# A change to a kernel

A Trainium2 kernel in raw Bass. Each change is traced through the code before it is run; then its result is given, and at the end why.

## The inputs

From the reference program:

~~~python
kernel_name = 'mk_gnn_resnorm_d4_gnn_r32_8f9b25'
~~~

The reference program's inputs, by name, type and shape:

~~~text
x: float32 [50000, 128]
src: int32 [25000]
dst: int32 [25000]
edge_attr_16: float32 [25000, 16]
L0_gnn_W_neigh: float32 [256, 128]
L0_gnn_b_neigh: float32 [128]
L1_gnn_W1: float32 [128, 128]
L1_gnn_W2: float32 [128, 128]
L2_gnn_Wl: float32 [512, 128]
L2_gnn_bl: float32 [512]
L2_gnn_Wr: float32 [512, 128]
L2_gnn_br: float32 [512]
L2_gnn_We: float32 [512, 16]
L2_gnn_att: float32 [4, 128]
L2_gnn_conv_bias: float32 [128]
L2_gnn_g1: float32 [128]
L2_gnn_beta1: float32 [128]
L2_gnn_W1: float32 [256, 128]
L2_gnn_b1: float32 [256]
L2_gnn_W2: float32 [128, 256]
L2_gnn_b2: float32 [128]
L2_gnn_g2: float32 [128]
L2_gnn_beta2: float32 [128]
L3_gnn_W1: float32 [128, 128]
L3_gnn_att_src1: float32 [2, 64]
L3_gnn_att_dst1: float32 [2, 64]
L3_gnn_b1: float32 [128]
L3_gnn_Wsk1: float32 [128, 128]
L3_gnn_bsk1: float32 [128]
L3_gnn_W2: float32 [128, 128]
L3_gnn_att_src2: float32 [2, 64]
L3_gnn_att_dst2: float32 [2, 64]
L3_gnn_b2: float32 [128]
L3_gnn_Wsk2: float32 [128, 128]
L3_gnn_bsk2: float32 [128]
~~~

## The kernel

This version passes the check below. Parts that the changes do not touch are left out, as marked.

~~~python
from contextlib import ExitStack
import numpy as np
import concourse.bass as bass
from concourse import mybir
F32, I32, F16, BF16, U16 = mybir.dt.float32, mybir.dt.int32, mybir.dt.float16, mybir.dt.bfloat16, mybir.dt.uint16
ALU, ACT, AX = mybir.AluOpType, mybir.ActivationFunctionType, mybir.AxisListType
P = 128
D = 128
NODES, EDGES = 50000, 25000
GB = 4
BLOCK = P * GB
SLOT = 6
NB = -(-NODES // BLOCK)
NPAD = NB * BLOCK
GC, SLOTS = 7, 4
TURN = GC * SLOTS
J = TURN * -(-EDGES // (P * TURN))
EPAD = P * J
TURNS = J // TURN
ROW = D + 4
HEADS, HD = 4, 4 * D
ATT_IN = 16
WD = 2 + ATT_IN
WS = 2
LOW = 256
HIGH = NPAD // LOW
# ... lines 27 to 29 left out
TILE = 2 * P
TILES = NPAD // TILE
RING, HOTS = 8, 3
BANK_BIT, ROW_BITS, HALF_WORDS = 28, 15, 4
STEPB = 6
WORDS = STEPB + 2
STEPS = -(-(TILES + J - 1) // (HOTS * STEPB)) * HOTS * STEPB
BATCHES = STEPS // STEPB
EQ = EPAD // TILE
EV, FED = 4, 20
SLICE, SLICES_IN = 6, 4
STEP_BLOCKS = [(b, min(P, STEPS - b)) for b in range(0, STEPS, P)]
# ... lines 42 to 58 left out
    def sb(self, name, shape, dt=F32):
        return self.stack.enter_context(self.nc.sbuf_tensor(f"{self.name}_{name}", shape, dt))
    def ps(self, name, shape, dt=F32):
        return self.stack.enter_context(self.nc.psum_tensor(f"{self.name}_{name}", shape, dt))
    def sem(self, name):
        s = self.nc.alloc_semaphore(f"{self.name}_{name}")
        self.sems.append(s)
        return s
# ... lines 67 to 73 left out
class Slots(list):
    base, order = 0, False
def slot_sems(ph, name, slots=SLOT):
    sems = Slots(ph.sem(f"{name}{s}") for s in range(slots))
    if name in ph.freed_names:
        sems.base = 1
        ph.freed.append(sems)
    return sems
def order_sem(ph, name, per_turn=1):
# ... lines 83 to 85 left out
        sems.base = SLOT * per_turn
        ph.freed.append(sems)
    return sems
def done(engine, sems, turn, s, per_turn=1):
# ... lines 90 to 93 left out
def free(engine, sems, turn, s, per_turn=1):
# ... lines 95 to 100 left out
def bank_free(engine, sems, turn, s, per_turn=1, banks=1):
# ... lines 102 to 111 left out
def constants(nc, keep, stack):
    def sb(name, shape, dt=F32):
        return stack.enter_context(nc.sbuf_tensor(name, shape, dt))
    keep.ident, keep.ones = sb("ident", [P, P]), sb("ones", [P, P])
    keep.ident_h, keep.ones_h = sb("ident_h", [P, P], F16), sb("ones_h", [P, P], F16)
    keep.tri_h, keep.iota_h = sb("tri_h", [P, P], F16), sb("iota_h", [P, LOW], F16)
    keep.ones_b, keep.ident_b = sb("ones_b", [P, P], BF16), sb("ident_b", [P, P], BF16)
    keep.eps, keep.minus_half, keep.minus_one = (sb(n, [P, GB]) for n in ("eps", "minus_half", "minus_one"))
    keep.node_of, keep.from_one, keep.chunk_no = sb("node_of", [P, TILE]), sb("from_one", [P, STEPS]), sb("chunk_no", [P, 2])
    keep.node_no = sb("node_no", [P, 2])
    with Phase(nc, "const") as ph:
# ... lines 123 to 125 left out
        with nc.Block() as block:
            @block.gpsimd
            def _(pool):
# ... lines 129 to 136 left out
                pool.affine_select(out=keep.ident[:, :], in_=keep.ident[:, :], compare_op=ALU.not_equal, fill=1.0,
                                   base=0, pattern=[[-1, P]], channel_multiplier=1).then_inc(shaped, 1)
                pool.affine_select(out=keep.tri_h[:, :], in_=keep.ones_h[:, :], compare_op=ALU.is_gt, fill=0.0,
                                   base=0, pattern=[[1, P]], channel_multiplier=-1).then_inc(shaped, 1)
# ... lines 141 to 155 left out
def sort_pass(nc, keep, name, words, digits, high, load, target):
    with Phase(nc, name, freed="written") as ph:
        pay = ph.sb("pay", [P, J, words])
        dig = ph.sb("dig", [P, J])
        key_i = ph.sb("key_i", [P, J], I32)
        onehot = ph.sb("onehot", [P, SLOTS, GC, digits], F16)
        digs = ph.sb("digs", [P, SLOTS, GC])
        place = ph.sb("place", [P, SLOTS, GC])
        place_i = ph.sb("place_i", [P, SLOTS, GC], I32)
        pay_s = ph.sb("pay_s", [P, SLOTS, GC, words])
        junk = ph.sb("junk", [P, 4, digits])
        hist = ph.sb("hist", [P, digits], F16)
        zero_h = ph.sb("zero_h", [P, P], F16)
        one_row = ph.sb("one_row", [P, digits])
        upto = ph.sb("upto", [P, digits])
        base = ph.sb("base", [P, digits])
        banks = ph.ps("banks", [P, 8, 512])
        hist_ps, total_ps, before_ps = (banks[:, i, :] for i in range(3))
        run_ps = [banks[:, 3 + q, :] for q in range(4)]
        loaded, digit_ready = ph.sem("loaded"), ph.sem("digit_ready")
        chain = ph.sem("chain")
        digs_ready, hot_ready, hot_used = ph.sem("digs_ready"), ph.sem("hot_ready"), ph.sem("hot_used")
        hist_done, hist_read = ph.sem("hist_done"), ph.sem("hist_read")
        sums_done, base_ready = ph.sem("sums_done"), ph.sem("base_ready")
        digs2_ready, hot2_ready = ph.sem("digs2_ready"), ph.sem("hot2_ready")
        run_ready, ranked = ph.sem("run_ready"), ph.sem("ranked")
        placed, go = ph.sem("placed"), ph.sem("go")
        scattered, written = slot_sems(ph, "scattered", SLOTS), slot_sems(ph, "written", SLOTS)
        with nc.Block() as block:
# ... lines 185 to 192 left out
            def _(dve):
# ... lines 194 to 207 left out
                def hot(turn, s, copied, made):
                    dve.tensor_copy(digs[:, s, :], dig[:, bass.ds(turn * TURN + s * GC, GC)]).then_inc(copied, 1)
                    dve.wait_ge(copied, turn * SLOTS + s + 1)
                    for k in range(GC):
                        ins = dve.tensor_scalar(onehot[:, s, k, :], keep.iota_h[:, 0:digits], digs[:, s, k:k + 1],
                                                None, ALU.is_equal)
                    ins.then_inc(made, 1)
# ... lines 215 to 227 left out
                with dve.Fori(0, TURNS) as turn:
                    for s in range(SLOTS):
# ... lines 230 to 239 left out
                        dve.tensor_copy(pay_s[:, s, :, :], pay[:, bass.ds(turn * TURN + s * GC, GC), :]).then_inc(placed, 1)
            @block.tensor
            def _(pe):
                pe.wait_ge(digit_ready, 1)
                pe.matmul(hist_ps[:, 0:digits], zero_h[:, :], keep.iota_h[:, 0:digits], start=True, stop=False,
                          skip_group_check=True)
                with pe.Fori(0, TURNS) as turn:
                    for s in range(SLOTS):
# ... lines 248 to 251 left out
                        ins.then_inc(hot_used, 1)
                pe.matmul(hist_ps[:, 0:digits], zero_h[:, :], keep.iota_h[:, 0:digits], start=False, stop=True,
                          skip_group_check=True).then_inc(hist_done, 1)
                pe.wait_ge(hist_read, 1)
                pe.matmul(total_ps[:, 0:digits], keep.ones_h[:, :], hist[:, :], start=True, stop=True)
                pe.matmul(before_ps[:, 0:digits], keep.tri_h[:, :], hist[:, :], start=True, stop=True).then_inc(sums_done, 1)
                pe.wait_ge(base_ready, 1)
                for q in range(4):
                    pe.matmul(run_ps[q][:, 0:digits], keep.ident[:, :], base[:, :], start=True, stop=False,
                              skip_group_check=True)
                with pe.Fori(0, TURNS) as turn:
                    for c in range(TURN):
                        if c % GC == 1:
                            pe.wait_ge(hot2_ready, turn * SLOTS + c // GC + 1)
                        pe.wait_ge(ranked, turn * TURN + c + 1)
# ... lines 267 to 270 left out
                        ins.then_inc(run_ready, 1)
            @block.gpsimd
            def _(pool):
                with pool.Fori(0, TURNS) as turn:
                    for s in range(SLOTS):
                        pool.wait_ge(placed, turn * (2 * SLOTS) + 2 * s + 2)
                        pool.sem_inc(go, 1)
                        for k in range(GC):
                            pool.indirect_dma_start(
                                out=target, out_offset=bass.IndirectOffsetOnAxis(ap=place_i[:, s, k:k + 1], axis=0),
                                in_=pay_s[:, s, k, :], in_offset=None).then_inc(scattered[s], 16)
                for s in range(SLOTS):
                    done(pool, scattered, TURNS - 1, s, 16 * GC)
def load_edges(nc, src, dst, attr):
    def load(block, ph, pay, loaded):
        ends = ph.sb("ends", [P, 2, J], I32)
        ends_in = ph.sem("ends_in")
        n = 16 if attr is not None else 0
        @block.sync
        def _(sp):
            keys = (dst, src) if attr is not None else (src, dst)
            for i, a in enumerate(keys):
                sp.dma_start(ends[:, i, :], a.rearrange("(p j) -> p j", p=P)).then_inc(ends_in, 16)
            if attr is not None:
                sp.dma_start(pay[:, :, 2:2 + ATT_IN], attr.rearrange("(p j) a -> p j a", p=P)).then_inc(loaded, 16)
        @block.gpsimd
        def _(pool):
            pool.wait_ge(ends_in, 32)
            pool.tensor_copy(pay[:, :, 0], ends[:, 0, :]).then_inc(loaded, 1)
            pool.tensor_copy(pay[:, :, 1], ends[:, 1, :]).then_inc(loaded, 1)
        return n + 2
    return load
def load_sorted(rows):
    def load(block, ph, pay, loaded):
        @block.sync
        def _(sp):
            sp.dma_start(pay[:, :, :], rows.rearrange("(p j) w -> p j w", p=P)).then_inc(loaded, 16)
        return 16
    return load
def linked(engine, sem):
    n = [0]
    def link(ins):
        n[0] += 1
        ins.then_inc(sem, 1)
        engine.wait_ge(sem, n[0])
    return link
class Edges:
    pass
def edge_tables(nc, keep, name, rows, words, stack, full):
    e = Edges()
    def sb(n, shape, dt=F32):
        return stack.enter_context(nc.sbuf_tensor(f"{name}_{n}", shape, dt))
# ... lines 323 to 328 left out
        e.key_i = sb("key_i", [P, J], I32)
# ... lines 330 to 333 left out
        e.same = [sb(f"same{t}", [P, 2, P]) for t in range(2)]
# ... lines 335 to 338 left out
    def lay_out(block, more, banks):
        ph = more.enter_context(Phase(nc, name + "t"))
        pay, key = ph.sb("pay", [P, J, words]), ph.sb("key", [P, J])
        after, before = ph.sb("after", [P, 1]), ph.sb("before", [P, 1])
# ... lines 343 to 347 left out
        loaded, chain, preset = ph.sem("loaded"), ph.sem("chain"), ph.sem("preset")
# ... lines 349 to 351 left out
        def _(act):
            act.dma_start(pay[:, :, :], view).then_inc(loaded, 16)
# ... lines 354 to 357 left out
        def _(dve):
# ... lines 359 to 390 left out
            dve.tensor_scalar(diag[:, 0, :], keep.ident[:, :], last, None, ALU.mult).then_inc(diag_ready, 1)
            dve.tensor_scalar(diag[:, 1, :], keep.ident[:, :], first, None, ALU.mult).then_inc(diag_ready, 1)
# ... lines 393 to 403 left out
        def _(pe):
            pe.wait_ge(diag_ready, 2)
            pe.matmul(spread[:, :, :], keep.ones[:, :], diag[:, :, :], start=True, stop=True).then_inc(spread_done, 1)
# ... lines 407 to 440 left out
def reduce_memory(ph, heads):
    run, diag = ph.sb("run", [P, heads, J]), ph.sb("diag", [P, 2, heads, P])
    cand, whole, ends = ph.sb("cand", [P, heads, 2, P]), ph.sb("whole", [P, heads]), ph.sb("ends", [P, 2, heads])
    spread_ps = [ph.ps(f"spread_ps{t}", [P, 512]) for t in range(2)]
    return run, diag, cand, whole, ends, spread_ps, ph.sem("diag_ready"), ph.sem("spread_done")
class Places:
    def __init__(self, engine, sem, first):
        self.engine, self.sem, self.first, self.n = engine, sem, first, 0
# ... lines 449 to 452 left out
    def wait(self, place):
        self.engine.wait_ge(self.sem, self.first + place)
# ... lines 455 to 464 left out
def attention_sum(nc, keep, name, e, agg, rows, weight, tail):
    groups = J // GC
    with Phase(nc, name) as ph:
# ... lines 468 to 472 left out
        with nc.Block() as block:
# ... lines 474 to 490 left out
            def _(dve):
                dve.memset(fixed[:, :], 0.0).then_inc(cleared, 1)
                dve.tensor_copy(rows[:, :, D:ROW], tail[:, :, :].rearrange("p w j -> p j w")).then_inc(tailed, 1)
                for g in range(groups):
# ... lines 495 to 507 left out
                    dve.sem_inc(summed, 1)
# ... lines 509 to 515 left out
def edge_sum(nc, keep, name, e, agg, prepare):
    out_width = agg.shape[1]
    with Phase(nc, name, freed="written") as ph:
# ... lines 519 to 522 left out
        scattered, written = slot_sems(ph, "scattered", SLOTS), slot_sems(ph, "written", SLOTS)
        step, summed = ph.sem("step"), ph.sem("summed")
        carried, fix_in, fix_done, fix_out = ph.sem("carried"), ph.sem("fix_in"), ph.sem("fix_done"), ph.sem("fix_out")
        with nc.Block() as block:
# ... lines 527 to 534 left out
            def _(pool):
                bound = pool.to_reg(NPAD - 1)
                pool.wait_ge(cleared, 2)
                for g in range(J // GC):
                    pool.wait_ge(summed, g + 1)
                    for k in range(GC):
                        c = g * GC + k
                        pool.indirect_dma_start(out=agg, out_offset=bass.IndirectOffsetOnAxis(ap=e.put_i[:, c:c + 1], axis=0),
                                                in_=msg[:, g % SLOTS, k, 0:out_width], in_offset=None, bounds_check=bound,
                                                oob_is_err=False).then_inc(scattered[g % SLOTS], 16)
# ... lines 545 to 548 left out
            def _(dve):
# ... lines 550 to 553 left out
                for turn in range(TURNS):
                    count = Places(dve, step, turn * per_turn)
                    for s in range(SLOTS):
# ... lines 557 to 566 left out
                        dve.sem_inc(summed, 1)
# ... lines 568 to 572 left out
            def _(pe):
                pe.wait_ge(summed, TURNS * SLOTS)
                pe.matmul(carry_ps[:, 0:D], e.carry[:, :], msg[:, SLOTS - 1, GC - 1, 0:D], start=True, stop=True)\
                    .then_inc(carried, 1)
def walk_tables(nc, keep, name, rows, words, stack, kept=None, krel_rows=None):
# ... lines 578 to 581 left out
    def sb(n, shape, dt=F32):
        return (stack if kept is None else kept).enter_context(nc.sbuf_tensor(f"{name}_{n}", shape, dt))
    e.other_i, e.krel = sb("other_i", [P, J], I32), sb("krel", [P, STEPS])
    e.table, e.close = sb("table", [1, BATCHES, WORDS], I32), sb("close", [1, TILES], I32)
    def lay_out(ph, block, banks, banks_free):
        pay, key_i = ph.sb("pay", [EQ, TILE, words]), ph.sb("key_i", [EQ, TILE], I32)
        high_i, low_i = ph.sb("high_i", [EQ, TILE], I32), ph.sb("low_i", [EQ, TILE], I32)
        high, low = ph.sb("high", [EQ, TILE], BF16), ph.sb("low", [EQ, TILE], BF16)
        first, starts, seen = ph.sb("first", [EQ, 2]), ph.sb("starts", [EQ, 2]), ph.sb("seen", [EQ, 2])
# ... lines 591 to 597 left out
        loaded, chain, marked, counted = ph.sem("loaded"), ph.sem("chain"), ph.sem("marked"), ph.sem("counted")
# ... lines 599 to 605 left out
        def load(engine):
            engine.dma_start(pay[:, :, :], rows.rearrange("(q r) w -> q r w", q=EQ)).then_inc(loaded, 16)
# ... lines 608 to 627 left out
        def _(dve):
# ... lines 629 to 642 left out
            link(dve.tensor_scalar(low_i[:, :], key_i[:, :], LOW - 1, None, ALU.bitwise_and))
# ... lines 644 to 646 left out
            for h in range(2):
                dve.tensor_scalar(chosen[:, h, :], begun_ps[0:EQ, 0:STEPS], keep.chunk_no[0:EQ, h:h + 1], None, ALU.is_equal)\
                    .then_inc(picked, 1)
            link(dve.tensor_tensor(tile_off[:, :], begun_ps[:, 0:STEPS], keep.from_one[:, :], ALU.subtract))
            if krel_rows is not None:
                link(dve.tensor_scalar(tile_no[:, :], tile_off[0:EQ, :], -1.0, 1.0, ALU.mult, ALU.add))
                for h in range(2):
                    dve.tensor_scalar(e.tile_hot[:, h, :], tile_no[:, :], keep.chunk_no[0:EQ, h:h + 1], None, ALU.is_equal)
# ... lines 655 to 658 left out
            link(dve.tensor_scalar(four_i[:, :, :], chunk_i[:, :, :], 2, None, ALU.logical_shift_right))
# ... lines 660 to 668 left out
            dve.sem_inc(related, 1)
        @block.tensor
        def _(pe):
            banks_free(pe)
            pe.wait_ge(loaded, 16)
            for h in range(2):
                ins = pe.transpose(other_ps[:, h, 0:EQ], pay[:, h * P:(h + 1) * P, 1], keep.ident[0:EQ, 0:EQ])
# ... lines 676 to 683 left out
            for of, to in ((high, high_ps), (low, low_ps)):
                for h in range(2):
                    ins = pe.matmul(to[:, 0:STEPS], of[:, h * P:(h + 1) * P], chosen[:, h, :], start=h == 0, stop=h == 1)
            ins.then_inc(keyed, 1)
            if krel_rows is not None:
                for b, (first, n) in enumerate(STEP_BLOCKS):
                    for h in range(2):
                        ins = pe.matmul(step_ps[0:n, b, h * EQ:(h + 1) * EQ], chosen[:, h, first:first + n],
                                        keep.ident_b[0:EQ, 0:EQ], start=True, stop=True)
                ins.then_inc(step_turned, 1)
                pe.wait_ge(related, 1)
                for b, (first, n) in enumerate(STEP_BLOCKS):
                    ins = pe.transpose(krel_ps[0:n, b, :], e.krel[:, first:first + n], keep.ident[:, :])
                ins.then_inc(krel_turned, 1)
    if krel_rows is not None:
        return e, lambda block, more, banks, banks_free: lay_out(more.enter_context(Phase(nc, name + "w")), block, banks, banks_free)
    with Phase(nc, name + "w") as ph:
        banks = ph.ps("banks", [P, 8, 512])
        with nc.Block() as block:
            lay_out(ph, block, banks, lambda pe: None)
# ... lines 704 to 731 stand in the diff
                sp.dma_start(ends[:, i, :], a.rearrange("(p j) -> p j", p=P)).then_inc(ends_in, 16)
        @block.scalar
        def _(act):
            act.wait_ge(ends_in, 16 * WS)
            for i in range(WS):
# ... lines 737 to 831 stand in the diff
        hot = ph.sb("hot", [P, HOTS, STEPB, TILE])
        ev = ph.sb("ev", [P, EV, 2, width])
        bank = ph.ps("bank", [P, RING * 512])
        got = [ph.sem(f"got{n}") for n in range(7)]
        ready, hot_ready, steps_done = ph.sem("ready"), ph.sem("hot_ready"), ph.sem("steps_done")
        begun, taken, cleared = ph.sem("begun"), ph.sem("taken"), ph.sem("cleared")
        stored = [ph.sem(f"stored{k}") for k in range(EV)]
        start.memory(ph)
        with nc.Block() as block:
            if by_source is not None:
                by_source.rank(nc, keep, ph, block, bank[:, :].rearrange("p (b w) -> p b w", b=RING))
            @block.gpsimd
            def _(pool):
                def landed(g):
                    pool.wait_ge(got[g % 7], 64 * (g // 7 + 1))
                    pool.sem_inc(ready, 1)
                for g in range(J // 4):
                    for c in range(4 * g, 4 * g + 4):
                        pool.indirect_dma_start(out=rows[:, c, 0:fetched], out_offset=None, in_=table,
                                                in_offset=bass.IndirectOffsetOnAxis(ap=e.other_i[:, c:c + 1], axis=0))\
# ... lines 852 to 856 left out
                if by_source is not None:
                    by_source.scatter_early(pool)
            @block.vector
            def _(dve):
                start.prepare(dve, rows)
                with dve.Fori(0, BATCHES // HOTS) as turn:
                    for s in range(HOTS):
                        dve.wait_ge(steps_done, turn * (HOTS * STEPB) + (s + 1) * STEPB)
                        for k in range(STEPB):
                            ins = dve.tensor_scalar(hot[:, s, k, :], keep.node_of[:, :],
                                                    e.krel[:, bass.ds(turn * (HOTS * STEPB) + s * STEPB + k, 1)], None, ALU.is_equal)
                        ins.then_inc(hot_ready, 1)
            @block.tensor
            def _(pe):
                for k in range(RING):
                    ins = pe.matmul(bank[:, k * 512:k * 512 + 2 * width], keep.ident_h[:, :],
                                    keep.iota_h[:, 0:1].broadcast_to([P, 2 * width]), start=True, stop=True)
                ins.then_inc(cleared, 1)
                flat, flat_rows = e.table[:, :, :].rearrange("o b w -> o (b w)"), rows[:, :, :].rearrange("p j w -> p (j w)")
                with pe.Fori(0, BATCHES // HOTS) as turn:
                    for s in range(HOTS):
                        why = "walk_tables counts steps, chunks and tiles"
                        word = []
                        for part in range(0, WORDS, HALF_WORDS):
                            word += nc.values_load_multi_w_load_instructions(
                                flat[0:1, bass.ds(turn * (HOTS * WORDS) + s * WORDS + part, HALF_WORDS)],
# ... lines 883 to 887 left out
                        for k in range(STEPB):
                            row = nc.s_assert_within(word[k] % (1 << ROW_BITS), 0, (J - 1) * ROW, skip_runtime_bounds_check_because=why)
                            to = nc.s_assert_within(word[k] >> (BANK_BIT - 9), 0, (RING - 1) * 512, skip_runtime_bounds_check_because=why)
                            for h in range(2):
                                ins = pe.matmul(bank[:, bass.ds(to + h * width, summed)], hot[:, s, k, h * P:(h + 1) * P],
# ... lines 893 to 895 left out
            def _(act):
                def tile_bank(k):
                    return bank[:, k % RING * 512:k % RING * 512 + 2 * width].rearrange("p (h d) -> p h d", h=2)
                for k in range(EV):
                    act.sem_inc(stored[k], 16)
                act.sem_inc(taken, 1)
# ... lines 902 to 904 left out
                act.sem_inc(steps_done, HOTS * STEPB)
# ... lines 906 to 954 left out
        self.loaded = [ph.sem(f"loaded{n}") for n in range(FED)]
# ... lines 956 to 977 left out
class PrepareGatv2:
    steps = (HEADS - 1) * GC
    def __init__(self, keep, xt, wl, bl_parts, alpha):
        self.keep, self.xt, self.wl, self.bl_parts, self.alpha = keep, xt, wl, bl_parts, alpha
    def start(self, block, ph, msg, cleared, written):
        xg, alpha_s = ph.sb("xg", [P, 2, GC, P]), ph.sb("alpha_s", [P, 2, GC])
        self.xl_ps = [ph.ps(f"xl_ps{q}", [P, HD]) for q in range(GC)]
        copied, staged = ph.sem("copied"), ph.sem("alpha_staged")
        self.xl_ready, self.used, self.first_head = ph.sem("xl_ready"), ph.sem("used"), ph.sem("first_head")
        @block.scalar
        def _(act):
            def copy(turn, c):
                if c % GC == 0:
                    s = c // GC
                    after(act, self.xl_ready, turn, c, GC + 1, TURN)
                    act.activation(xg[:, s % 2].rearrange("p k n -> p (k n)"),
                                   self.xt[:, bass.ds((turn * TURN + c) * P, GC * P)], ACT.Copy).then_inc(copied, 1)
# ... lines 995 to 1008 left out
        def _(pe):
            def product(turn, c):
                s, k = c // GC, c % GC
                if k == 0:
                    pe.wait_ge(copied, turn * SLOTS + s + 1)
# ... lines 1014 to 1018 left out
    def __call__(self, dve, turn, s, msg, count, add_before):
# ... lines 1020 to 1029 left out
        for k in range(0, GC, 2):
# ... lines 1031 to 1037 left out
            dve.sem_inc(self.used, len(pair))
# ... lines 1039 to 1041 left out
def after(engine, sem, turn, place, lag, per_turn):
# ... lines 1043 to 1047 left out
        self.engine, self.sem, self.first, self.per_turn, self.n = engine, sem, turn * per_turn, per_turn, 0
# ... lines 1049 to 1065 left out
def norm_sums(dve, aside, r, stats, mv, done):
    for g in range(GB):
        ins = dve.bn_stats(stats[:, g, :], r[:, g, :])
    aside(ins)
    aside.wait()
    dve.sem_inc(aside.sem, 1)
    aside.n += 1
    for g in range(GB):
        ins = dve.bn_aggr(mv[:, g, :], stats[:, g, :])
# ... lines 1075 to 1091 left out
        ins = act.activation(out[:, g, 0:D], r[:, g, :], ACT.Identity, bias=shift[:, g:g + 1], scale=rstd[:, g:g + 1])
# ... lines 1093 to 1095 left out
        ins = dve.tensor_scalar(out[:, g, 0:D], r[:, g, :], mv[:, g, 0:1], rstd[:, g:g + 1], ALU.subtract, ALU.mult)
# ... lines 1097 to 1102 left out
def pipeline(engine, *stages, per_turn=SLOT, total=NB, written_out=False):
    most = max(lag for lag, _ in stages)
    first = most // per_turn + 1
# ... lines 1106 to 1110 left out
    for turn in range(first):
        steps(turn, True)
    if written_out:
        for turn in range(first, total // per_turn):
# ... lines 1115 to 1118 left out
    for turn in range(total // per_turn, -(-(total + most) // per_turn)):
        steps(turn, True)
def node_sage(nc, keep, x_turned, agg, w, bias, y1, by_source):
    with Phase(nc, "n0", freed="turned added stored y_ready x1_ready sums_ready meaned inverted") as ph:
# ... lines 1123 to 1135 left out
        chain, parts_split, parts_in = ph.sem("chain"), ph.sem("parts_split"), ph.sem("parts_in")
# ... lines 1137 to 1144 left out
        sorted_in = [ph.sem(f"sorted_in{n}") for n in range(8)]
        with nc.Block() as block:
            @block.sync
            def _(sp):
                sp.dma_start(wa[:, :], w[0:D, :]).then_inc(weights, 16)
                sp.dma_start(wb[:, :], w[D:2 * D, :]).then_inc(weights, 16)
                sp.dma_start(b[:, :], bias.unsqueeze(0)).then_inc(weights, 16)
# ... lines 1152 to 1157 left out
                    sp.dma_start(ag[:, s], block_rows(agg, turn, s)).then_inc(ag_in[s], 16)
                    sp.wait_ge(y_ready[s], used)
                    sp.dma_start(xt[:, s], block_turned(x_turned, turn, s)).then_inc(x_in[s], 16)
                every_block(sp, load)
            @block.gpsimd
            def _(pool):
                pool.wait_ge(cleared, 2)
                def degree(turn, s):
                    st = Steps(pool, pool_step, turn * SLOT + s, 1)
                    done(pool, ag_in, turn, s, 16)
                    free(pool, sums_ready, turn, s)
                    free(pool, meaned, turn, s)
                    free(pool, added, turn, s)
                    pool.tensor_tensor(q[:, s, 0, :], ag[:, s, :, D], keep.ones[:, 0:GB], ALU.add).then_inc(counted[s], 1)
                    done(pool, counted, turn, s)
                    st(pool.tensor_tensor(part[:, s, :], q[:, s, 0, :], ninths[:, :], ALU.mult))
                    st.wait()
                    pool.tensor_tensor(part[:, s, :], part[:, s, :], keep.ones[:, 0:GB], ALU.add).then_inc(mixed[s], 1)
                def factor(turn, s):
                    done(pool, mixed, turn, s)
# ... lines 1178 to 1190 stand in the diff
                pe.wait_ge(parts_in, 16 * 3 * GB)
                def turn_over(turn, s):
                    done(pe, meaned, turn, s)
                    bank_free(pe, moved, turn, s, 1, BANKS)
                    for g in range(GB):
                        ins = pe.transpose(at_ps[s % BANKS][:, g, :], ag[:, s, g, 0:D], keep.ident[:, :])
                    ins.then_inc(turned[s], 1)
                def product(turn, s):
                    done(pe, x_in, turn, s, 16)
                    done(pe, moved, turn, s)
                    bank_free(pe, x1_ready, turn, s, 1, YBANKS)
                    pe.matmul(y_ps[s % YBANKS][:, :, :], keep.ones_b[0:3, :], bias_parts[:, :, :], start=True, stop=False, skip_group_check=True)
                    for g in range(GB):
                        pe.matmul(y_ps[s % YBANKS][:, g, :], xt[:, s, g, :], wa[:, :], start=False, stop=False, skip_group_check=True)
                        ins = pe.matmul(y_ps[s % YBANKS][:, g, :], at[:, s, g, :], wb[:, :], start=False, stop=g == GB - 1,
                                        skip_group_check=True)
                    ins.then_inc(y_ready[s], 1)
                pipeline(pe, (2, turn_over), (3, product))
            @block.scalar
            def _(act):
# ... lines 1211 to 1234 left out
            def _(dve):
# ... lines 1236 to 1238 left out
                link = linked(dve, chain)
                dve.wait_ge(weights, 48)
                link(dve.tensor_tensor(wa[:, :], wa[:, :], keep.ident[:, :], ALU.add))
                split_bf16(dve, link, b[:, :], b_rest[:, :], [p[:, :] for p in bias_part])
                dve.sem_inc(parts_split, 1)
                dve.sem_inc(w_ready, 1)
                def sums(turn, s):
# ... lines 1246 to 1251 left out
                    dve.sem_inc(steps, 1)
# ... lines 1253 to 1276 left out
def node_gcn(nc, keep, y1, agg, w, beta, x2, beside):
    with Phase(nc, "n1", freed="xp_ready turned y_ready sums_ready stored out_ready") as ph:
# ... lines 1279 to 1287 left out
        weights, chain, w_ready, w_turned, w_made = (ph.sem(n) for n in ("weights", "chain", "w_ready", "w_turned", "w_made"))
# ... lines 1289 to 1293 left out
        with nc.Block() as block:
# ... lines 1295 to 1317 left out
            def _(pe):
                pe.wait_ge(w_ready, 1)
                pe.transpose(t_ps[0][:, 0, :], w1[:, :], keep.ident[:, :]).then_inc(w_turned, 1)
# ... lines 1321 to 1329 left out
                def product(turn, s):
# ... lines 1331 to 1333 left out
                    for g in range(GB):
                        ins = pe.matmul(y_ps[s % YBANKS][:, g, :], xt[:, s, g, :], wm[:, :], start=False, stop=g == GB - 1,
                                        skip_group_check=True)
# ... lines 1337 to 1356 left out
            def _(dve):
# ... lines 1358 to 1362 left out
                dve.sem_inc(w_ready, 1)
                dve.wait_ge(w_turned, 1)
                link(dve.tensor_copy(mix_t[:, :], t_ps[0][:, 0, :]))
                dve.sem_inc(w_ready, 1)
# ... lines 1367 to 1376 left out
                def sums(turn, s):
# ... lines 1378 to 1384 left out
                    dve.sem_inc(steps, 1)
# ... lines 1386 to 1399 left out
ATT_PARTS = ((0, 0), (0, 1), (0, 2), (1, 0), (1, 1), (2, 0))
PARTS_IN = len(ATT_PARTS) * ATT_IN + 3
def gatv2_weights(nc, keep, stack, w, edges, att):
    g = Keep()
    def sb(name, shape, dt=F32):
        return stack.enter_context(nc.sbuf_tensor(f"gat2_{name}", shape, dt))
    g.wl, g.wr, g.att = sb("wl", [P, HD]), sb("wr", [P, HD]), sb("att", [P, HD])
    g.edge, g.bl_parts = sb("edge", [PARTS_IN, HD], BF16), sb("bl_parts", [3, HD], BF16)
    def lay_out(block, more):
        ph = more.enter_context(Phase(nc, "g2w"))
# ... lines 1410 to 1413 left out
        loaded, chain, summed, edge_in, spread = (ph.sem("loaded"), ph.sem("chain"), ph.sem("summed"), ph.sem("edge_in"),
                                                 ph.sem("spread"))
        @block.sync
        def _(sp):
            sp.dma_start(both[0:1, 0, :], w["bl"].unsqueeze(0)).then_inc(loaded, 16)
            sp.dma_start(both[0:1, 1, :], w["br"].unsqueeze(0)).then_inc(loaded, 16)
            sp.dma_start(we[:, :], w["We"]).then_inc(loaded, 16)
            sp.dma_start(conv[:, :], w["conv_bias"].unsqueeze(0)).then_inc(loaded, 16)
# ... lines 1422 to 1425 left out
        def rest():
# ... lines 1427 to 1438 left out
            def _(dve):
# ... lines 1440 to 1447 left out
                dve.sem_inc(summed, 1)
        return rest
    return g, lay_out
def gatv2_logits(nc, keep, e, g, x, xt, logits, conv_bias, agg):
    with Phase(nc, "lg", freed="turned") as ph:
# ... lines 1453 to 1458 left out
        junk = ph.sb("junk", [P, 2, HD])
# ... lines 1460 to 1469 left out
        with nc.Block() as block:
            @block.sync
            def _(sp):
# ... lines 1473 to 1478 left out
                sp.wait_ge(begun, 16 * NB)
# ... lines 1480 to 1510 left out
            def _(act):
                ph.free_slots(act)
                def move(turn, c):
                    s, k, q = c // GC, c % GC, c % 2
                    act.wait_ge(turned[s], turn * GC + k + 1 + turned.base)
# ... lines 1516 to 1518 left out
                    act.activation(xt[:, bass.ds((turn * TURN + c) * P, P)], tr_ps[q][:, 0, :], ACT.Copy).then_inc(kept, 1)
# ... lines 1520 to 1525 left out
            def _(dve):
                ones = len(ATT_PARTS) * ATT_IN
                dve.memset(parts[:, :, :, ones:PARTS_IN], 1.0).then_inc(parts_ready, 1)
                def split(turn, c):
# ... lines 1530 to 1534 left out
                    dve.wait_ge(turned[(s - 2) % SLOTS], (turn + (s - 2) // SLOTS + 1) * GC + turned.base)
# ... lines 1536 to 1549 left out
                def score(turn, c):
# ... lines 1551 to 1559 left out
                    if k == GC - 1:
                        dve.wait_ge(scored, turn * TURN + c + 1)
                        dve.tensor_copy(logits[:, :, bass.ds(turn * TURN + s * GC, GC)], sums[:, s % 2]).then_inc(grouped, 1)
                pipeline(dve, (0, split), (5, leaky), (6, score), per_turn=TURN, total=J)
SLOPE = 0.2
def softmax(nc, keep, e, heads, logits, out, name, make_logits=None, top=None, total=None):
    with Phase(nc, name) as ph:
        mem = reduce_memory(ph, heads)
        red = ph.sb("red", [P, heads, J])
        chain, ready, done = ph.sem("chain"), ph.sem("ready"), ph.sem("done")
        top = top if top is not None else red[:, :, :]
        with nc.Block() as block:
            @block.vector
            def _(dve):
# ... lines 1574 to 1578 left out
                dve.sem_inc(ready, 1)
# ... lines 1580 to 1602 left out
def gat_edges(nc, keep, name, e, on_dst, krel_rows, h, a_nodes, a_edges, agg):
    with ExitStack() as stack:
        def sb(n, shape):
            return stack.enter_context(nc.sbuf_tensor(f"{name}_{n}", shape, F32))
        rows, a_dst = sb("rows", [P, J, ROW]), sb("a_dst", [P, GAT_HEADS, J])
        with Phase(nc, name + "g") as ph:
# ... lines 1609 to 1611 left out
            hot = ph.sb("hot", [P, 2, 2, SLICE * P], BF16)
            found, turned = ph.sb("found", [P, GAT_HEADS, STEPS]), ph.sb("turned", [P, GAT_HEADS, len(STEP_BLOCKS), P])
            ordered = ph.sb("ordered", [EQ, GAT_HEADS, 2, P])
            banks = ph.ps("banks", [P, 8, 512])
            got = [ph.sem(f"got{n}") for n in range(7)]
            loaded, node_ready, split, parts_ready = (ph.sem(n) for n in ("loaded", "node_ready", "split", "parts_ready"))
            krel_in, hot_ready, hot_used = [ph.sem(f"krel_in{n}") for n in range(SLICES_IN)], ph.sem("hot_ready"), ph.sem("hot_used")
# ... lines 1619 to 1739 left out
def node_gatv2(nc, keep, x2, agg, w, gat, x3, h3, a3):
    with Phase(nc, "n2", freed="y_ready h_out h_ready turned3 x3_out turned1 x3_ready residual f_ready") as ph:
# ... lines 1742 to 1758 left out
        weights, chain, w_ready, folded = ph.sem("weights"), ph.sem("chain"), ph.sem("w_ready"), ph.sem("folded")
# ... lines 1760 to 1769 left out
        with nc.Block() as block, nc.allow_non_contiguous_dma(reason="the FFN's first bias, a column for each half"):
# ... lines 1771 to 1871 left out
            def _(pe):
# ... lines 1873 to 1878 left out
                def ffn2(turn, s):
                    done(pe, gelued, turn, s, 2)
                    bank_free(pe, normed2, turn, s, 1, BANKS)
                    pe.matmul(y_ps[s % BANKS][:, :, :], keep.ones_b[0:3, :], bias_parts[:, :, :], start=True, stop=False,
                              skip_group_check=True)
                    for g in range(GB):
                        pe.matmul(y_ps[s % BANKS][:, g, :], xt1[:, s, g, :], g1_diag[:, :], start=False, stop=False,
                                  skip_group_check=True)
# ... lines 1887 to 1953 left out
        self.total, self.share = ph.sb("total", [P, SLOT, GB, GAT_HEADS]), ph.sb("share", [P, 2, SLOT, GB, GAT_HEADS])
# ... lines 1955 to 2012 left out
def node_gat(nc, keep, x3, h3, agg, one, two, s2, h2, a2):
    with Phase(nc, "n3", freed="h_out product_ready r_ready share_ready exps_ready u_ready s_out turned added") as ph:
# ... lines 2015 to 2023 left out
        weights, chain, w_ready = ph.sem("weights"), ph.sem("chain"), ph.sem("w_ready")
# ... lines 2025 to 2028 left out
        with nc.Block() as block, nc.allow_non_contiguous_dma(reason="two biases, a float on each partition"):
# ... lines 2030 to 2056 left out
            def _(dve):
# ... lines 2058 to 2064 left out
                def total(turn, s):
# ... lines 2066 to 2074 left out
            def _(pe):
# ... lines 2076 to 2082 left out
                def residual(turn, s):
# ... lines 2084 to 2087 left out
                    for g in range(GB):
                        ins = pe.matmul(r_ps[:, g, :], a.u[:, s, 0, g, :], keep.ident[:, :], start=False, stop=g == GB - 1,
                                        skip_group_check=True)
# ... lines 2091 to 2131 left out
def edge_shares(nc, keep, name, e, on_dst, krel_rows, h, a_nodes, values_edges, shares_edges, rows, share):
# ... lines 2133 to 2136 left out
    with ExitStack() as stack:
        vals = stack.enter_context(nc.sbuf_tensor(f"{name}_vals", [P, values, J], F32))
        with Phase(nc, name + "g") as ph:
# ... lines 2140 to 2142 left out
            hot = ph.sb("hot", [P, 2, 2, SLICE * P], BF16)
            found, turned = ph.sb("found", [P, values, STEPS]), ph.sb("turned", [P, values, len(STEP_BLOCKS), P])
            ordered = ph.sb("ordered", [EQ, values, 2, P])
            banks = ph.ps("banks", [P, 8, 512])
# ... lines 2147 to 2269 left out
            chain, ready, raised = ph.sem("chain"), ph.sem("ready"), ph.sem("raised")
# ... lines 2271 to 2326 left out
def upto(engine, sem, turn, s, lag=0, per_block=1):
# ... lines 2328 to 2336 left out
        hot = ph.sb("hot", [P, HOTS, STEPB, TILE])
# ... lines 2338 to 2475 left out
        total_ps = ph.ps("total_ps", [P, 1])
        pay, raw, ends = ph.sb("pay", [P, J, WD]), ph.sb("raw", [P, J, ATT_IN]), ph.sb("ends", [P, J], I32)
        attr_in, ends_in, laid, stored = (ph.sem(n) for n in ("attr_in", "ends_in", "laid", "stored"))
        loaded, chain, counted, summed, preset = (ph.sem(n) for n in ("loaded", "chain", "counted", "summed", "preset"))
# ... lines 2480 to 2527 left out
        keep = Keep()
# ... lines 2529 to 2539 left out
                banks = ph.ps("banks", [P, 8, 512])
# ... lines 2541 to 2592 left out
~~~

## The check

Each version is built for the chip and then run in the instruction-level simulator with its race detector on. The run must end, and the outputs must be finite and agree with the reference within bounds. A version can fail by a data race, a semaphore race, a deadlock, NaN or inf, wrong values, a read of memory that it has not written, or a refusal by the build. The simulator fills memory that was never written with NaN and refuses most reads of bytes that still belong to an earlier tile.

## Change 1, to the kernel above

~~~diff
--- before.py
+++ after.py
@@ -704,28 +704,29 @@
     return e
 def tile_rows(a, turn, k):
     return a.rearrange("(b p h) d -> b p h d", p=P, h=2)[bass.ds(turn * TILE_TURN + k, 1)].squeeze(0)
-EARLY = 112
+EARLY = 0
+DIGITS_AT_ONCE, COLUMNS_AT_ONCE = 7, 14
+assert HIGH % DIGITS_AT_ONCE == 0 and J % COLUMNS_AT_ONCE == 0
 class BySource:
     def __init__(self, nc, stack, src, dst, target):
         self.ends, self.target = (src, dst), target
         self.pay = stack.enter_context(nc.sbuf_tensor("by_src_pay", [P, J, WS], F32))
         self.place_i = stack.enter_context(nc.sbuf_tensor("by_src_place_i", [P, J], I32))
     def rank(self, nc, keep, ph, block, banks):
-        digits, pay = HIGH, self.pay
+        digits, pay, few, columns = HIGH, self.pay, DIGITS_AT_ONCE, COLUMNS_AT_ONCE
         ends = ph.sb("ends", [P, WS, J], I32)
-        dig, key_i = ph.sb("dig", [P, J]), ph.sb("key_i", [P, J], I32)
-        onehot, digs = ph.sb("onehot", [P, SLOTS, GC, digits], F16), ph.sb("digs", [P, SLOTS, GC])
-        place, junk = ph.sb("place", [P, SLOTS, GC]), ph.sb("junk", [P, 4, digits])
-        hist, zero_h = ph.sb("hist", [P, digits], F16), ph.sb("zero_h", [P, P], F16)
-        one_row, total, base = ph.sb("one_row", [P, digits]), ph.sb("total", [P, digits]), ph.sb("base", [P, digits])
+        dig, key_i = ph.sb("dig", [P, J], F16), ph.sb("key_i", [P, J], I32)
+        onehot = ph.sb("onehot", [P, 2, columns, digits], F16)
+        same, run, found = (ph.sb(n, [P, few, 1 + J]) for n in ("same", "run", "found"))
+        ones = ph.sb("ones", [P, few * (1 + J)])
+        hist, hist_h, first = ph.sb("hist", [P, digits]), ph.sb("hist_h", [P, digits], F16), ph.sb("first", [P, digits])
+        one_row, total, step = ph.sb("one_row", [P, digits]), ph.sb("total", [P, digits]), ph.sb("step", [P, digits])
+        place = ph.sb("place", [P, J])
         hist_ps, total_ps, before_ps = (banks[:, i, :] for i in range(3))
-        run_ps = [banks[:, 3 + q, :] for q in range(4)]
-        ends_in, loaded, digit_ready, chain = (ph.sem(n) for n in ("ends_in", "loaded", "digit_ready", "chain"))
-        digs_ready, first_hot, hot_used = ph.sem("digs_ready"), ph.sem("first_hot"), ph.sem("hot_used")
-        hist_done, hist_read, sums_done, base_ready = (ph.sem(n) for n in ("hist_done", "hist_read", "sums_done", "base_ready"))
-        digs2_ready, hot2_ready = ph.sem("digs2_ready"), ph.sem("hot2_ready")
-        run_ready, ranked, self.placed = ph.sem("run_ready"), ph.sem("ranked"), ph.sem("placed")
-        self.scattered = [ph.sem(f"scattered{n}") for n in range(7)]
+        ends_in, loaded, chain = (ph.sem(n) for n in ("ends_in", "loaded", "chain"))
+        first_hot, hot_used, hist_done, hist_read, sums_done, base_ready, self.placed = (
+            ph.sem(n) for n in ("first_hot", "hot_used", "hist_done", "hist_read", "sums_done", "base_ready", "placed"))
+        self.scattered, self.loaded = [ph.sem(f"scattered{n}") for n in range(7)], loaded
         @block.sync
         def _(sp):
             for i, a in enumerate(self.ends):
@@ -737,95 +738,70 @@
                 act.activation(pay[:, :, i], ends[:, i, :], ACT.Copy).then_inc(loaded, 1)
         @block.vector
         def _(dve):
-            dve.memset(zero_h[:, :], 0.0)
+            link = linked(dve, chain)
             dve.memset(one_row[:, :], 1.0)
-            dve.sem_inc(hot_used, SLOTS)
-            dve.sem_inc(ranked, 4)
-            dve.memset(onehot[:, :], 0.0).then_inc(digit_ready, 1)
+            dve.memset(ones[:, :], 1.0)
+            dve.memset(found[:, :, :], 0.0)
             dve.wait_ge(ends_in, 16 * WS)
-            dve.wait_ge(digit_ready, 1)
-            dve.tensor_scalar(key_i[:, :], ends[:, 0, :], LOW.bit_length() - 1, None, ALU.logical_shift_right).then_inc(chain, 1)
-            dve.wait_ge(chain, 1)
-            dve.tensor_copy(dig[:, :], key_i[:, :]).then_inc(chain, 1)
-            dve.wait_ge(chain, 2)
-            def hot(turn, s, copied, made):
-                dve.tensor_copy(digs[:, s, :], dig[:, bass.ds(turn * TURN + s * GC, GC)]).then_inc(copied, 1)
-                dve.wait_ge(copied, turn * SLOTS + s + 1)
-                for k in range(GC):
-                    ins = dve.tensor_scalar(onehot[:, s, k, :], keep.iota_h[:, 0:digits], digs[:, s, k:k + 1],
-                                            None, ALU.is_equal)
-                ins.then_inc(made, 1)
-            with dve.Fori(0, TURNS) as turn:
-                for s in range(SLOTS):
-                    dve.wait_ge(hot_used, turn * SLOTS + s + 1)
-                    hot(turn, s, digs_ready, first_hot)
+            link(dve.tensor_scalar(key_i[:, :], ends[:, 0, :], LOW.bit_length() - 1, None, ALU.logical_shift_right))
+            link(dve.tensor_copy(dig[:, :], key_i[:, :]))
+            for g in range(J // columns):
+                if g >= 2:
+                    dve.wait_ge(hot_used, g - 1)
+                dve.tensor_tensor(onehot[:, g % 2, :, :], keep.iota_h[:, 0:digits].unsqueeze(1).broadcast_to([P, columns, digits]),
+                                  dig[:, g * columns:(g + 1) * columns].unsqueeze(2).broadcast_to([P, columns, digits]), ALU.is_equal)\
+                    .then_inc(first_hot, 1)
             dve.wait_ge(hist_done, 1)
-            dve.tensor_copy(hist[:, :], hist_ps[:, 0:digits]).then_inc(hist_read, 1)
-            dve.memset(onehot[:, SLOTS - 1, :, :], 0.0).then_inc(chain, 1)
+            link(dve.tensor_copy(hist[:, :], hist_ps[:, 0:digits]))
+            link(dve.tensor_tensor(hist[:, :], hist[:, :], hist_ps[:, digits:2 * digits], ALU.add))
+            dve.tensor_copy(hist_h[:, :], hist[:, :]).then_inc(hist_read, 1)
             dve.wait_ge(sums_done, 1)
-            dve.tensor_tensor_scan(total[:, :], one_row[:, :], total_ps[:, 0:digits], 0.0, ALU.mult, ALU.add).then_inc(chain, 1)
-            dve.wait_ge(chain, 4)
-            dve.tensor_tensor(base[:, :], total[:, :], total_ps[:, 0:digits], ALU.subtract).then_inc(chain, 1)
-            dve.wait_ge(chain, 5)
-            dve.tensor_tensor(base[:, :], base[:, :], before_ps[:, 0:digits], ALU.add).then_inc(base_ready, 1)
-            with dve.Fori(0, TURNS) as turn:
-                for s in range(SLOTS):
-                    hot(turn, s, digs2_ready, hot2_ready)
-                    dve.wait_ge(hot2_ready, turn * SLOTS + s + 1)
-                    for k in range(GC):
-                        c = s * GC + k
-                        dve.wait_ge(run_ready, turn * TURN + c + 1)
-                        dve.tensor_tensor_reduce(junk[:, c % 4, :], onehot[:, s, k, :], run_ps[c % 4][:, 0:digits],
-                                                 1.0, 0.0, ALU.mult, ALU.add, place[:, s, k:k + 1]).then_inc(ranked, 1)
-                    dve.wait_ge(ranked, turn * TURN + (s + 1) * GC + 4)
-                    dve.tensor_copy(self.place_i[:, bass.ds(turn * TURN + s * GC, GC)], place[:, s, :]).then_inc(self.placed, 1)
+            link(dve.tensor_tensor_scan(total[:, :], one_row[:, :], total_ps[:, 0:digits], 0.0, ALU.mult, ALU.add))
+            link(dve.tensor_tensor(first[:, :], total[:, :], total_ps[:, 0:digits], ALU.subtract))
+            dve.tensor_tensor(first[:, :], first[:, :], before_ps[:, 0:digits], ALU.add).then_inc(base_ready, 1)
+            dve.wait_ge(base_ready, 1)
+            link(dve.tensor_tensor(total[:, :], first[:, :], hist[:, :], ALU.add))
+            link(dve.tensor_tensor(step[:, 1:digits], first[:, 1:digits], total[:, 0:digits - 1], ALU.subtract))
+            link(dve.tensor_scalar(step[:, 0:digits:few], first[:, 0:digits:few], -1.0, None, ALU.add))
+            flat_same, flat_run = (a[:, :, :].rearrange("p d c -> p (d c)") for a in (same, run))
+            for d in range(0, digits, few):
+                dve.tensor_copy(same[:, :, 0], step[:, d:d + few])
+                link(dve.tensor_tensor(same[:, :, 1:1 + J], keep.iota_h[:, d:d + few].unsqueeze(2).broadcast_to([P, few, J]),
+                                       dig[:, :].unsqueeze(1).broadcast_to([P, few, J]), ALU.is_equal))
+                link(dve.tensor_tensor_scan(flat_run, ones[:, :], flat_same, 0.0, ALU.mult, ALU.add))
+                link(dve.tensor_tensor(run[:, :, 1:1 + J], run[:, :, 1:1 + J], same[:, :, 1:1 + J], ALU.mult))
+                link(dve.tensor_tensor(found[:, :, 1:1 + J], found[:, :, 1:1 + J], run[:, :, 1:1 + J], ALU.add))
+            link(dve.tensor_reduce(place[:, :], found[:, :, 1:1 + J].rearrange("p d c -> p c d"), AX.X, ALU.add))
+            dve.tensor_copy(self.place_i[:, :], place[:, :]).then_inc(self.placed, 1)
         @block.tensor
         def _(pe):
-            pe.wait_ge(digit_ready, 1)
-            pe.matmul(hist_ps[:, 0:digits], zero_h[:, :], keep.iota_h[:, 0:digits], start=True, stop=False,
-                      skip_group_check=True)
-            with pe.Fori(0, TURNS) as turn:
-                for s in range(SLOTS):
-                    pe.wait_ge(first_hot, turn * SLOTS + s + 1)
-                    for k in range(GC):
-                        ins = pe.matmul(hist_ps[:, 0:digits], keep.ident_h[:, :], onehot[:, s, k, :],
-                                        start=False, stop=False, skip_group_check=True)
-                    ins.then_inc(hot_used, 1)
-            pe.matmul(hist_ps[:, 0:digits], zero_h[:, :], keep.iota_h[:, 0:digits], start=False, stop=True,
-                      skip_group_check=True).then_inc(hist_done, 1)
+            pairs = columns // 2
+            for g in range(J // columns):
+                pe.wait_ge(first_hot, g + 1)
+                for k in range(pairs):
+                    ins = pe.matmul(hist_ps[:, 0:2 * digits], keep.ident_h[:, :],
+                                    onehot[:, g % 2, 2 * k:2 * k + 2, :].rearrange("p k d -> p (k d)"),
+                                    start=(g, k) == (0, 0), stop=(g, k) == (J // columns - 1, pairs - 1), skip_group_check=True)
+                ins.then_inc(hot_used, 1)
+            pe.wait_ge(hot_used, J // columns)
+            pe.sem_inc(hist_done, 1)
             pe.wait_ge(hist_read, 1)
-            pe.matmul(total_ps[:, 0:digits], keep.ones_h[:, :], hist[:, :], start=True, stop=True)
-            pe.matmul(before_ps[:, 0:digits], keep.tri_h[:, :], hist[:, :], start=True, stop=True).then_inc(sums_done, 1)
+            pe.matmul(total_ps[:, 0:digits], keep.ones_h[:, :], hist_h[:, :], start=True, stop=True)
+            pe.matmul(before_ps[:, 0:digits], keep.tri_h[:, :], hist_h[:, :], start=True, stop=True).then_inc(sums_done, 1)
             pe.wait_ge(base_ready, 1)
-            for q in range(4):
-                pe.matmul(run_ps[q][:, 0:digits], keep.ident[:, :], base[:, :], start=True, stop=False,
-                          skip_group_check=True)
-            with pe.Fori(0, TURNS) as turn:
-                for c in range(TURN):
-                    if c % GC == 1:
-                        pe.wait_ge(hot2_ready, turn * SLOTS + c // GC + 1)
-                    pe.wait_ge(ranked, turn * TURN + c + 1)
-                    for b in range(c - 4, c):
-                        b = b % TURN
-                        ins = pe.matmul(run_ps[c % 4][:, 0:digits], keep.ident_h[:, :], onehot[:, b // GC, b % GC, :],
-                                        start=False, stop=False, skip_group_check=True)
-                    ins.then_inc(run_ready, 1)
-            pe.wait_ge(ranked, J + 4)
-        self.loaded = loaded
     def scatter(self, pool, c, landed):
         return pool.indirect_dma_start(out=self.target, out_offset=bass.IndirectOffsetOnAxis(ap=self.place_i[:, c:c + 1], axis=0),
                                        in_=self.pay[:, c, :], in_offset=None).then_inc(landed, 16)
     def scatter_early(self, pool):
         pool.wait_ge(self.loaded, WS)
+        pool.wait_ge(self.placed, 1)
         for c in range(EARLY):
-            pool.wait_ge(self.placed, c // GC + 1)
             self.scatter(pool, c, self.scattered[c // 4 % 7])
             if c % 4 == 3 and c >= 11:
                 g = c // 4 - 2
                 pool.wait_ge(self.scattered[g % 7], 64 * (g // 7 + 1))
-        for g in (EARLY // 4 - 2, EARLY // 4 - 1):
+        for g in range(max(EARLY // 4 - 2, 0), EARLY // 4):
             pool.wait_ge(self.scattered[g % 7], 64 * (g // 7 + 1))
-        pool.wait_ge(self.placed, J // GC)
 def walk(nc, keep, name, e, rows, table, summed, out, start, by_source=None):
     width, fetched = out.shape[1], table.shape[1]
     with Phase(nc, name) as ph:
@@ -1178,13 +1154,16 @@
                     free(pool, stored, turn, s, 16)
                     pool.tensor_tensor(o[:, s, :, D + 1], part[:, s, :], q[:, s, 0, :], ALU.mult).then_inc(added[s], 1)
                 def sort(turn, s):
-                    k = turn * SLOT + s
-                    c = k + EARLY
-                    if k >= 8 and c - 8 < J:
-                        pool.wait_ge(sorted_in[k % 8], 16 * (k // 8))
-                    if c < J:
-                        by_source.scatter(pool, c, sorted_in[k % 8])
+                    for i in range(2):
+                        k = (turn * SLOT + s) * 2 + i
+                        c = k + EARLY
+                        if k >= 8 and c - 8 < J:
+                            pool.wait_ge(sorted_in[k % 8], 16 * (k // 8))
+                        if c < J:
+                            by_source.scatter(pool, c, sorted_in[k % 8])
                 pipeline(pool, (0, degree), (4, factor), (0, sort), written_out=True)
+                for k in range(NB * 2, J - EARLY + 8):
+                    pool.wait_ge(sorted_in[k % 8], 16 * (k // 8))
             @block.tensor
             def _(pe):
                 pe.wait_ge(w_ready, 1)
~~~

### Trace

1. Hunks in order.
- Hunk 1: `EARLY` goes from 112 to 0. New constants few = 7 and columns = 14. `dig` becomes F16, `onehot` becomes [P, 2, 14, digits], `hist` becomes F32, `place` becomes [P, J], and `same`, `run`, `found`, `ones`, `hist_h`, `first`, `step` are new. `run_ps` and `digit_ready`, `digs*`, `hot2_ready`, `run_ready`, `ranked` are removed.
- Hunk 2: DVE makes broadcast one-hots, folds two histogram halves and ranks by scan. PE accumulates 2*digits columns into bank 0. `scatter_early` waits `placed >= 1`.
- Hunk 3: `sort` issues two scatters per block, and a tail loop of waits on `sorted_in` is added.

2. Constants. J = 28 * ceil(25000/3584) = 196. NB = 98, NPAD = 50176, HIGH = 196. 196 % 7 = 0 and 196 % 14 = 0, so the assert holds. There are 14 groups of 7 pairs and 28 digit passes. 2*digits = 392 fits in 512 fp32 columns. Digits up to 195 and per-partition counts up to 196 are exact in F16.

3. Space in bytes per partition. The old rank took: ends 1568, dig and key_i 1568, onehot 10976, digs and place 224, junk 3136, hist and zero_h 648, three rows 2352, about 20.5 KB. The new rank takes: ends 1568, dig 392, key_i 784, onehot 10976, same/run/found 3 * 5516 = 16548, ones 5516, hist/hist_h/first 1960, three rows 2352, place 784, for 40880. Growth is about 20 KB. `rows` at [P, 196, 132] F32 is 103488, `hot` is 18432, and `ev` adds a few KB. The shapes of the rest are left out, so the total cannot be formed. The visible part is about 170 KB of roughly 208 KiB.

4. The `onehot` ring. Is a slot overwritten while PE reads it? At g = 2 DVE waits `hot_used >= 1`, which is the completion of group 0's last matmul. The Trainium skill, "TensorE: Matmul & The Clock Gate", states that matmuls complete in program order, so all of group 0 is done. At g = 13 the wait is `>= 12`, so group 11 (slot 1) is done. The preload `sem_inc(hot_used, SLOTS)` is removed, so the counts begin at 0 as needed. PE waits `first_hot >= g + 1`. The ring is closed both ways.

5. Bank 0. `start=(g, k) == (0, 0)` writes columns 0:392, and all later matmuls accumulate there. `pe.wait_ge(hot_used, 14)` precedes `pe.sem_inc(hist_done, 1)`, so the sequencer increment follows real completion. DVE copies the first half, links, then adds `hist_ps[:, digits:2 * digits]` with one PSUM input. `hist_read` guards `hist_h` for PE. Banks 1 and 2 are read after `sums_done`. `pe.wait_ge(base_ready, 1)` stands before the walk's clearing matmuls over all eight banks, and `base_ready` comes after every DVE PSUM read through the links. The removed wait `ranked >= J + 4` guarded only `run_ps`, which no longer exists.

6. The three memsets carry no increment. Are they ordered before their readers? `one_row`, `ones` and `found` are set first. After them come linked instructions whose completion DVE waits on, and the first readers are many links later. The Trainium skill, "PSUM — Partial Sum Buffer", gives the VectorE queue as strict FIFO. The warning in "VectorE: DVE Perf Modes" concerns consecutive operations without a semaphore, and it says that a semaphore or an intervening operation removes the stale read. Here `link(... logical_shift_right)` is that wait.

7. The digit loop. `dve.tensor_copy(same[:, :, 0], step[:, d:d + few])` is unlinked.
- It reads `step`, whose last writer is linked.
- It overwrites column 0 that the previous scan read, and three links lie between the two.
- Its neighbour writes `same[:, :, 1:1 + J]`, which is disjoint.
- The scan reads column 0 after `link(dve.tensor_tensor(same[:, :, 1:1 + J] ...))`. That is an intervening operation plus a completion wait on the same queue.

`flat_same` is fully written, with 7 * 197 elements matching `ones`. `found[:, :, 0]` is set by the memset and never read. `step[:, 0]` comes from the strided write `0:digits:few`, so no unwritten byte is read.

8. Arithmetic. `first[p, d]` is the exclusive digit prefix plus the counts in earlier partitions, the old `base`.
- For row 0 of a pass, the scan starts at `first[d] - 1` and rises by one per match. The r-th match holds first + r - 1, a zero-based rank.
- It ends at first[d] - 1 + hist[d].
- The next row adds `step[d+1]` = first[d+1] - first[d] - hist[d] and reaches first[d+1] - 1.
- At d = 189 the rows are 189..195, all in range.

Each column matches one digit in one pass, so `found` holds a single nonzero term or zero per column, and the reduce over `p c d` with AX.X gives the place. Order within a partition is by column, as before. Values stay below 25088 and are exact in fp32. The digit of padded edges depends on left-out input preparation. If the digit lay outside 0..195, the old code would also have produced place 0.

9. Operands. The broadcast tensor_tensor calls have both inputs in SBUF from partition 0, in F16, with F16 or F32 output. A zero step is an element step along the partition, and dim 0 is unchanged. The scan with two SBUF inputs starts both in quadrant 0. The reduce accumulates F32 into F32. Element alignment holds everywhere. The Trainium skill does not say whether an I32 to F16 `tensor_copy` is checked further.

10. `scatter_early` with EARLY = 0. Both loops are empty: `range(0)` and `range(max(-2, 0), 0)`. Pool waits `loaded >= 2` and `placed >= 1`, and DVE increments `placed` once, independent of pool. DVE then continues to `start.prepare`, so no cycle forms. `place_i` and `pay` are complete before the phase ends.

11. `sort`. k runs 0..195 over 98 blocks, and c = k < J always holds.
- k = 8 waits `sorted_in[0] >= 16`, which is scatter 0.
- k = 100 waits `sorted_in[4] >= 192`, the 12 scatters 4..92.
- k = 195 waits `sorted_in[3] >= 384`, the 24 scatters 3..187.

Each semaphore has one DMA in flight. The tail runs k = 196..203. k = 196 needs `sorted_in[4] >= 384`, and scatters 4..188 number 24. k = 200 needs `sorted_in[0] >= 400`, and scatters 0..192 number 25. k = 203 covers scatter 195. `written_out=True` gives Python integers for the `if` tests. The guard in `steps` is left out. With total = NB it should stop at block 97. In `sort`, extra blocks would only make the tail's waits.

12. Weighing. No fault follows from the printed lines. The riskiest new access is the scan's read of `same[:, :, 0]`, written by the unlinked copy and closed by `link(dve.tensor_tensor(same[:, :, 1:1 + J] ...))`. The remaining risks are SBUF space, whose total cannot be formed, and builder limits on the broadcast operands. The forecast is a pass.

Verdict before the run: it passes the check (chance of passing: 71 in 100).

### Result

The version passed the check.

## Why change 1 passed

A near version failed with a data race:

~~~text
RaceCondition: Single-core race (core 0)
WRITE(e0_step) without proper synchronization with prior op WRITE(e0_step) which is DVE instruction #125, but this WRITE is only synchronized with DVE instructions through #124.
Prior Instruction I-2112 : DVE TensorTensor wait:S[e0_chain]>=7 out=[dt.float32@e0_step_set+1:[[196, 128], [1, 195]]] in=[dt.float32@e0_first_set+1:[[196, 128], [1, 195]], dt.float32@e0_total_set:[[196, 128], [1, 195]]] op=AluOpType.subtract 
[cut]
~~~

From that version to this one:

~~~diff
--- before.py
+++ after.py
@@ -762,5 +762,5 @@
             dve.wait_ge(base_ready, 1)
             link(dve.tensor_tensor(total[:, :], first[:, :], hist[:, :], ALU.add))
-            dve.tensor_tensor(step[:, 1:digits], first[:, 1:digits], total[:, 0:digits - 1], ALU.subtract)
+            link(dve.tensor_tensor(step[:, 1:digits], first[:, 1:digits], total[:, 0:digits - 1], ALU.subtract))
             link(dve.tensor_scalar(step[:, 0:digits:few], first[:, 0:digits:few], -1.0, None, ALU.add))
             flat_same, flat_run = (a[:, :, :].rearrange("p d c -> p (d c)") for a in (same, run))
@@ -1155,6 +1155,6 @@
                     pool.tensor_tensor(o[:, s, :, D + 1], part[:, s, :], q[:, s, 0, :], ALU.mult).then_inc(added[s], 1)
                 def sort(turn, s):
-                    for i in range(3):
-                        k = (turn * SLOT + s) * 3 + i
+                    for i in range(2):
+                        k = (turn * SLOT + s) * 2 + i
                         c = k + EARLY
                         if k >= 8 and c - 8 < J:
@@ -1163,4 +1163,6 @@
                             by_source.scatter(pool, c, sorted_in[k % 8])
                 pipeline(pool, (0, degree), (4, factor), (0, sort), written_out=True)
+                for k in range(NB * 2, J - EARLY + 8):
+                    pool.wait_ge(sorted_in[k % 8], 16 * (k // 8))
             @block.tensor
             def _(pe):
~~~

The rewritten ranking runs on DVE as a chain, and `link` puts an increment of `chain` on each instruction that it wraps and waits for it. The tightest spot is `step`, written twice in a row. `step[:, 1:digits]` takes columns 1 to 195, then `step[:, 0:digits:few]` overwrites columns 0, 7, ..., 189. The two share 27 columns, 7 to 189, where the second value, `first - 1`, must land last, since each scan starts from it.

The near version left the first write unlinked. Its message names `WRITE(e0_step)` against prior I-2112, the subtract with output `[1, 195]` at offset 1, DVE instruction #125, while the later write is synchronized only through #124. The message is cut before naming the later write; the strided `tensor_scalar` is the only other writer of `step` in `rank`. `link(dve.tensor_tensor(step[:, 1:digits], ...))` closes the pair. The other lines that differ, in `sort` and the tail waits on `sorted_in`, do not touch `step`.

The rule comes from the message: two DVE writes to the same bytes need proper synchronization that covers the first, such as a semaphore wait, and queue order does not count. The Trainium skill, "VectorE: DVE Perf Modes", measures stale reads after a same-engine write and does not cover write after write, so harm on a chip is not shown. The simulator pass settles nothing about the chip.

The trace in hindsight. Steps 4, 5, 7 and 11 carried the pass. The overlap on `step` was missed: step 7 says only "whose last writer is linked" and never tests the two writes that share 27 columns. Step 12 therefore ranked the read of `same[:, :, 0]` as riskiest, where the near run points at `step`. The result settles the SBUF space of step 3, the I32 to F16 copy and broadcast operands of step 9, and, for the checker, the unlinked memsets and copy of steps 6 and 7. Step 3's total, step 8's padded digits and step 11's guard in `steps` rested on left-out lines.

To carry over. In raw Bass, when a DVE tile is filled by one write and then patched by a strided write, list the shared columns and check that before the second write a wait covers the first, through its own increment or that of a later DVE compute instruction, or that an explicit drain stands between them.
